# A change to a kernel

A Trainium2 kernel in Tile for eight cores. Each change is traced through the code before it is run; then its result is given, and at the end why.

## The inputs

From the reference program:

~~~python
kernel_name = 'mk_perceiver_d1_seqx_r4_e1e522'
~~~

The reference program's inputs, by name, type and shape, before any split over the cores:

~~~text
x: bfloat16 [64, 64, 256]
ctx_768: bfloat16 [64, 256, 192]
L0_xattn_Wv: bfloat16 [128, 256]
L0_xattn_bv: bfloat16 [128]
L0_xattn_Wt: bfloat16 [128, 192]
L0_xattn_bt: bfloat16 [128]
L0_attn_wq: bfloat16 [256, 256]
L0_attn_bq: bfloat16 [256]
L0_attn_wk: bfloat16 [256, 256]
L0_attn_bk: bfloat16 [256]
L0_attn_wv: bfloat16 [256, 256]
L0_attn_bv: bfloat16 [256]
L0_attn_wo: bfloat16 [256, 256]
L0_attn_bo: bfloat16 [256]
L0_ffn_router_w: bfloat16 [256, 14]
L0_ffn_w1: bfloat16 [14, 256, 512]
L0_ffn_b1: bfloat16 [14, 512]
L0_ffn_w2: bfloat16 [14, 512, 256]
L0_ffn_b2: bfloat16 [14, 256]
~~~

## The kernel

This version passes the check below. Parts that the changes do not touch are left out, as marked.

~~~python
from concourse import bass, mybir
from concourse.libnrt import PhysicalAddress, get_dma_mask_from_physical, logical_to_physical_core_id
BF = mybir.dt.bfloat16
F32 = mybir.dt.float32
I16 = mybir.dt.int16
U32 = mybir.dt.uint32
I32 = mybir.dt.int32
A = mybir.AluOpType
ACTF = mybir.ActivationFunctionType
X = mybir.AxisListType.X
ENG = mybir.EngineType
E = 14
NT = 4
PHASES = (((0, 1, 2, 3), 64, 7),)
PHASE_OF = {t: i for i, (tiles, _, _) in enumerate(PHASES) for t in tiles}
LN_EPS = 1e-5
ARMS = 128
def input_shard_spec():
    ax = ("core_a", "core_b", "hbm")
    return {"x": (ax, None, None), "ctx_768": (ax, None, None)}
HOPS = {"VV": 0.13, "AA": 0.15, "GG": 0.1, "PP": 0.0, "VA": 0.13, "VP": 0.17, "VG": 0.15, "PV": 0.2, "PA": 0.2, "PG": 0.2, "AV": 0.13, "AP": 0.2, "AG": 0.19}
SWITCH = 0.11
LEAD = 0.5
LOAD = 1.3
WINDOW = 0.04
BANKS = 7
FILL = 0.131
TICK = 3.413
BUSY = 1.75
class Bank:
    def __init__(self, shape, dt, name, long=False):
        self.shape, self.dt, self.name, self.long = shape, dt, name, long
        self.ap, self.users = None, 0
    def __getitem__(self, k):
        return self.ap[k]
    def rearrange(self, *a, **k):
        return self.ap.rearrange(*a, **k)
class Op:
    def __init__(self, num, engs, fn, banks, prio, rows, table, lat, cfg):
        self.num, self.engs, self.fn, self.banks, self.prio, self.rows, self.table, self.lat, self.cfg = num, engs, fn, banks, prio, rows, table, lat, cfg
        self.main = min(engs, key=engs.get)
        self.cost = min(engs.values())
        self.preds, self.succs, self.first = set(), [], 0.0
class Sched:
    def __init__(self, avail):
        self.avail = avail
        self.ops, self.writer, self.readers = [], {}, {}
        self.clock0, self.ticks0, self.prio, self.group = {}, {}, 0.0, (0, 0)
    def __call__(self, engs, cost, fn, r=(), w=(), prio=0.0, rows=1.0, table=None, lat=0.0, cfg="f"):
        banks = [b for b in dict.fromkeys((*r, *w)) if isinstance(b, Bank)]
        op = Op(len(self.ops), engs if isinstance(engs, dict) else {engs: cost}, fn, banks, prio + self.prio, rows, table, lat, cfg)
# ... lines 52 to 72 left out
    def plan(self, nudge):
        n = len(self.ops)
        level, end, start, eng_of = [0.0] * n, [None] * n, [0.0] * n, [None] * n
# ... lines 76 to 80 left out
        free = [(0.0, i) for i in range(BANKS)]
        clock = dict.fromkeys("PAVGXZ", 0.0)
        clock.update(self.clock0)
        ticks, table, cfg, held = dict(self.ticks0), "exp", "f", 0
# ... lines 85 to 87 left out
        def enter(o):
            est = {}
            for e in o.engs:
                est[e] = max([o.first] + [end[p.num] + HOPS.get(eng_of[p.num] + e, 0.2) for p in o.preds])
            ready[o] = est
        def pe(t, cost, rows):
            tick = int(t / TICK)
            slow = 1.0 if ticks.get(tick - 1, 0.0) >= BUSY else 1.6
            ticks[tick] = ticks.get(tick, 0.0) + rows * cost
            return cost * slow
# ... lines 98 to 174 left out
    def tail(self, end):
        store = 0.0
        for f in sorted(end[o.num] for o in self.last):
            store = max(store + 0.1, f + 3.18) + 1.28
        return store + 1.46
# ... lines 180 to 193 left out
def kernel(tc, ins, outs):
    nc = tc.nc
    V, ACT, PE, GP, SP = nc.vector, nc.scalar, nc.tensor, nc.gpsimd, nc.sync
# ... lines 197 to 201 left out
    ):
        def sb(shape, dt, name):
            return cst.tile(shape, dt, name=name)
        rot = {}
        def wk(shape, dt, name, t, n=2):
            k = (name, t % n)
            if k not in rot:
                rot[k] = sb(shape, dt, f"{name}_{t % n}")
            return rot[k]
# ... lines 211 to 213 left out
        for i, nm in enumerate(("wq", "wk", "wv", "wo")):
            avail[nm + "_n"] = 6.6 + 0.4 * i
        junk = sb([128, 256], BF, "junk")
        jp = ps.tile([128, 512], F32, name="jp", tag=f"bank{BANKS}")
        def filler(n):
            for _ in range(n):
                PE.matmul(jp[:, 0:256], junk[:, 0:128], junk[:], start=True, stop=True)
        eng = {"V": V, "A": ACT, "G": GP}
        def cp(e, dst, src):
            if e == "A":
                ACT.copy(dst, src)
            else:
                eng[e].tensor_copy(dst, src)
        def square(e, dst, src):
            if e == "A":
                ACT.activation(dst, src, ACTF.Square)
            else:
                eng[e].tensor_tensor(dst, src, src, A.mult)
        def cpb(e, dst, src, bias):
            if e == "A":
                ACT.activation(dst, src, ACTF.Identity, bias=bias, scale=1.0)
            else:
                eng[e].tensor_scalar(dst, src, bias, None, A.add)
        def load(table):
            ACT.preload_act_table_set({"exp": "natural_log_exp_and_others", "gelu": "gelu_and_others"}[table])
        do = Sched(avail)
# ... lines 240 to 248 left out
        ctx_all = sb([128, NT * 768], BF, "ctx_all")
# ... lines 250 to 254 left out
        wn = {}
        for i, nm in enumerate(("wq", "wk", "wv", "wo")):
            wn[nm] = wn_all[:, 512 * i:512 * i + 512].rearrange("p (c d) -> p c d", c=2)
            SP.dma_start(out=wn[nm], in_=ins["L0_attn_" + nm].rearrange("(c p) d -> p c d", p=128))
        rw = sb([128, 2, E], BF, "rw")
        b1n = sb([128, 512], BF, "b1n")
        b2n = sb([128, 256], BF, "b2n")
        GP.memset(b1n[:], 0.0)
        GP.memset(b2n[:], 0.0)
        SP.dma_start(out=rw[:], in_=ins["L0_ffn_router_w"].rearrange("(k p) e -> p k e", p=128))
        SP.dma_start(out=b1n[0:E, :], in_=ins["L0_ffn_b1"][:, :])
# ... lines 266 to 268 left out
        for g in range(7):
            e = slice(2 * g, 2 * g + 2)
            SP.dma_start(out=w1[:, e], in_=ins["L0_ffn_w1"][e].rearrange("e (k p) f -> p e k f", p=128))
        for g in range(7):
            e = slice(2 * g, 2 * g + 2)
            SP.dma_start(out=w2[:, e], in_=ins["L0_ffn_w2"][e].rearrange("e (k p) f -> p e k f", p=128))
        every = [sb([128, 8, 256], BF, f"every{t}") for t in range(NT)]
        ident = sb([128, 128], BF, "ident")
        iof = sb([128, 128], F32, "iof")
        pcol = sb([128, 1], F32, "pcol")
        rows = sb([4, 128], BF, "rows")
        epsc = sb([128, 1], F32, "epsc")
        vepsc = sb([128, 1], F32, "vepsc")
        tinyc = sb([128, 1], F32, "tinyc")
        ones = sb([128, 128], BF, "ones")
        wtT = sb([128, 4, 128], BF, "wtT")
        hv = sb([128, 8], F32, "hv")
        hm0 = sb([128, 8], F32, "hm0")
        hm = sb([128, 8], F32, "hm")
        bqh = sb([128, 2, 16], BF, "bqh")
        col1 = sb([128, 2], F32, "col1")
        bvrow = sb([128, 256], BF, "bvrow")
        borow = sb([128, 256], BF, "borow")
        wT = {nm: sb([128, 2, 16, 32] if nm in ("wq", "wk") else [128, 2, 256], BF, nm + "_T") for nm in wn}
        nmp = [sb([128, 4, 4, 32], BF, f"nmp{t}") for t in range(NT)]
        vz = [[sb([128, 16, 17], BF, f"vz{t}{b}") for b in range(2)] for t in range(NT)]
        upper = sb([128, 128], BF, "upper")
        identf = sb([128, 128], F32, "identf")
        io14 = sb([128, E], F32, "io14")
        ek = sb([128, E], BF, "ek")
        skf = [sb([128, E * n], I16, f"skf{i}") for i, (_, n, _) in enumerate(PHASES)]
        skp = [sb([128, -(-E // (128 // n))], F32, f"skp{i}") for i, (_, n, _) in enumerate(PHASES)]
        ohs = sb([128, E, 64], BF, "ohs")
        x3 = sb([128, NT, 256], F32, "x3")
        wgt = sb([128, NT], F32, "wgt")
        key = sb([128, NT], F32, "key")
        ohp = [sb([128, 128], BF, f"oh{t}") for t in range(NT)]
        oh = [o_[:, 0:E] for o_ in ohp]
        xn3 = [sb([128, 256], BF, f"xn3_{t}") for t in range(NT)]
        perm_all = sb([128, 3, 896], BF, "perm_all")
        perm = [perm_all[:, t] for t in range(3)] + [sb([128, E * PHASES[PHASE_OF[3]][1]], BF, "perm3")[:]]
        keyr = sb([128, NT, 128], I16, "keyr")
        x2 = [sb([128, 256], F32, f"x2_{t}") for t in range(NT)]
        colb = sb([128, 4], F32, "colb")
        bvc, btc = colb[:, 0:1], colb[:, 1:2]
        wvT = sb([128, 2, 128], BF, "wvT")
        vT = [sb([128, 128], BF, f"vT{t}") for t in range(NT)]
        vn2 = [sb([128, 1], F32, f"vn2_{t}") for t in range(NT)]
        xsT = [sb([128, 2, 896], BF, "xsT")]
        hid = [sb([128, 4, 896], BF, "hid")]
        permT = [sb([128, 7, 512], BF, "permT")]
        y = [sb([128, 7, 256], BF, "y")]
        cnt = sb([1, 1], I32, "cnt")
        keyb = sb([128, NT], F32, "keyb")
        skpb = sb([128, 1], F32, "skpb")
        ohT = sb([128, 512], BF, "ohT")
        fin = [sb([128, 256], BF, f"fin{t}") for t in range(NT)]
        with (
            tc.collective(replica_groups=[list(range(8))], shared_outs=[e_[:] for e_ in every], sems=NT) as cc,
        ):
          with tc.manual_schedule():
            ACT.preload_act_table_set("natural_log_exp_and_others")
            GP.iota(iof[:], [[1, 128]], base=0, channel_multiplier=0, allow_small_or_imprecise_dtypes=True)
            GP.iota(pcol[:], [[1, 1]], base=0, channel_multiplier=1, allow_small_or_imprecise_dtypes=True)
            GP.dma_start(out=rows[0:1, :], in_=ins["L0_xattn_bv"].unsqueeze(0))
            GP.dma_start(out=rows[1:2, :], in_=ins["L0_xattn_bt"].unsqueeze(0))
            GP.dma_start(out=rows[2:4, :], in_=ins["L0_attn_bq"].rearrange("(c p) -> c p", c=2))
            V.memset(junk[:], 0.5)
            V.memset(epsc[:], LN_EPS)
            V.memset(tinyc[:], 2.0 ** -63)
            V.memset(vepsc[:], 1e-8)
            V.memset(ones[:], 1.0)
            V.tensor_scalar(ident[:], iof[:], pcol[:], None, A.is_equal)
            for nm in ("wq", "wk"):
                V.memset(wT[nm][:, :, :, 16:32], 0.0)
            GP.iota(hv[:], [[-16, 8]], base=0, channel_multiplier=1, allow_small_or_imprecise_dtypes=True)
            GP.memset(bvrow[:], 0.0)
            GP.memset(borow[:], 0.0)
            GP.dma_start(out=bvrow[0:1, :], in_=ins["L0_attn_bv"].unsqueeze(0))
            GP.dma_start(out=borow[0:1, :], in_=ins["L0_attn_bo"].unsqueeze(0))
            filler(14)
            do.ticks0[0] = 2.0
            do.clock0.update(V=2.3, G=4.9, A=2.9, P=3.4)
            def c_hm():
                V.tensor_scalar(hm0[:], hv[:], 0.0, None, A.is_ge)
                V.scalar_tensor_tensor(hm[:], hv[:], 15.5, hm0[:], A.is_lt, A.mult)
                V.memset(bqh[:], 0.0)
                for i in range(2):
                    V.tensor_reduce(col1[:, i:i + 1], ident.rearrange("p (i d) -> p i d", d=32)[:, :, 16 + i], X, A.add)
            do("V", 0.5, c_hm, r=["ident", "hv"], w=["hm", "bqh", "col1"])
            for t in range(NT):
                do({"G": 0.46, "V": 0.28}, 0, lambda e, t=t: eng[e].memset(nmp[t][:], 0.0), w=[("nmp", t, i) for i in range(4)])
                def c_vz(e, t=t):
                    for b in range(2):
                        eng[e].memset(vz[t][b][:], 0.0)
                        eng[e].memset(vz[t][b][64 * b:64 * b + 64, :, 16:17], 1.0)
                do({"G": 1.05, "V": 0.85}, 0, c_vz, w=[("vz", t, 0), ("vz", t, 1)])
            def c_iotas():
                GP.iota(io14[:], [[1, E]], base=0, channel_multiplier=0, allow_small_or_imprecise_dtypes=True)
                GP.memset(ek[:], 0.0)
                GP.iota(ek[0:1, :], [[1024, E]], base=0, channel_multiplier=0, allow_small_or_imprecise_dtypes=True)
                for ph, (_, n, _) in enumerate(PHASES):
                    per = 128 // n
                    for i in range(per):
                        GP.iota(skp[ph][n * i:n * i + n, :], [[1024 * per, -(-E // per)]], base=1024 * i, channel_multiplier=1, allow_small_or_imprecise_dtypes=True)
            do("G", 0.45, c_iotas, w=["io14", "ek", "skp"])
            for t in range(NT):
                do({"G": 0.25, "V": 0.1}, 0, lambda e, t=t: eng[e].memset(ohp[t][:], 0.0), w=[("oh", t)])
            do({"G": 0.58, "V": 0.2}, 0, lambda e: eng[e].tensor_scalar(upper[:], iof[:], pcol[:], None, A.is_gt), w=["upper"])
            do({"G": 0.58, "V": 0.2}, 0, lambda e: eng[e].tensor_scalar(identf[:], iof[:], pcol[:], None, A.is_equal), w=["identf"])
            for i, (_, n, _) in enumerate(PHASES):
                do("G", 0.014 * n, lambda i=i, n=n: GP.iota(skf[i][:], [[1024, E], [1, n]], base=0, channel_multiplier=0, allow_small_or_imprecise_dtypes=True), w=[("skf", i)])
            do("G", 0.87, lambda: GP.tensor_copy(ohs[:], ident[:, 0:E].unsqueeze(2).to_broadcast([128, E, 64])), r=["ident"], w=["ohs"])
            def layernorm(src, dst, nm, t, rk, wkey):
                st = wk([128, 6], F32, "st" + nm, t, 4)
                mv = wk([128, 2], F32, "mv" + nm, t, 4)
                lv = wk([128, 1], F32, "lv" + nm, t, 4)
                rs = wk([128, 1], F32, "rs" + nm, t, 4)
                k = ("ln" + nm, t)
                do("V", 0.33, lambda: V.bn_stats(st[:], src), r=[rk], w=[(k, "st")])
                do("V", 0.08, lambda: V.bn_aggr(mv[:], st[:]), r=[(k, "st")], w=[(k, "mv")])
                do("A", 0.14, lambda: ACT.activation(lv[:], mv[:, 1:2], ACTF.Ln, bias=epsc[:], scale=1.0), r=[(k, "mv")], w=[(k, "lv")], table="exp")
                do("A", 0.14, lambda: ACT.activation(rs[:], lv[:], ACTF.Exp, scale=-0.5), r=[(k, "lv")], w=[(k, "rs")], table="exp")
                nb = wk([128, 1], F32, "nb" + nm, t, 4)
                def apply(e):
                    if e == "A":
                        ACT.activation(nb[:], mv[:, 0:1], ACTF.Copy, scale=-1.0)
                        ACT.activation(nb[:], nb[:], ACTF.Identity, scale=rs[:])
                        ACT.activation(dst, src, ACTF.Identity, bias=nb[:], scale=rs[:])
                    else:
                        eng[e].tensor_scalar(dst, src, mv[:, 0:1], rs[:], A.subtract, A.mult)
                do({"V": 0.26 if nm == "1" else 0.32, "A": 1.06}, 0, apply, r=[rk, (k, "mv"), (k, "rs")], w=[wkey])
            pw = Bank([128, 4, 128], BF, "pw")
            def f():
                for i in range(4):
                    PE.transpose(pw[:, i, :], wt_n[:, 128 * i:128 * i + 128], ident[:])
            do("P", 0.33, f, r=["xwt", "ident"], w=[pw])
            do({"V": 0.33, "A": 0.48}, 0, lambda e: cp(e, wtT[:], pw[:]), r=[pw], w=["wtT"])
            pv_ = Bank([128, 3, 128], BF, "pwv")
            def f():
                PE.transpose(pv_[:, 0, :], wv_n[:, 0:128], ident[:])
                PE.transpose(pv_[:, 1, :], wv_n[:, 128:256], ident[:])
            do("P", 0.13, f, r=["xwv", "ident"], w=[pv_])
            do("A", 0.27, lambda: ACT.copy(wvT[:], pv_[:, 0:2, :]), r=[pv_], w=["wvT"])
            pr_ = Bank([128, 4], BF, "prow")
            do("P", 0.03, lambda: PE.transpose(pr_[:], rows[:], ident[0:4, 0:4]), r=["rows", "ident"], w=[pr_], cfg="4")
            do("A", 0.06, lambda: ACT.copy(colb[:], pr_[:]), r=[pr_], w=["colb"])
            def load_w(nm):
                q = Bank([128, 2, 256], BF, "pw_" + nm)
                def f():
                    for k in range(2):
                        for c in range(2):
                            PE.transpose(q[:, k, c * 128:(c + 1) * 128], wn[nm][:, c, k * 128:(k + 1) * 128], ident[:])
                do("P", 0.24, f, r=[nm + "_n", "ident"], w=[q])
                if nm in ("wq", "wk"):
                    for k in range(2):
                        do("A", 0.27, lambda k=k: ACT.copy(wT[nm][:, k, :, 0:16], q[:, k].rearrange("p (h d) -> p h d", d=16)), r=[q], w=[(nm, k)])
                    if nm == "wk":
                        def f():
                            for c in range(2):
                                V.tensor_scalar(bqh[:, c, 8 * c:8 * c + 8], hm[:], colb[:, 2 + c:3 + c], None, A.mult)
                        do("V", 0.25, f, r=["hm", "colb"], w=["bqh"])
                        pb = Bank([128, 2, 16], F32, "pbq")
                        def f():
                            for k in range(2):
                                for c in range(2):
                                    PE.matmul(pb[:, k, :], wn["wk"][:, c, k * 128:(k + 1) * 128], bqh[:, c, :], start=c == 0, stop=c == 1)
                        do("P", 0.12, f, r=["bqh", "wk_n"], w=[pb])
                        do("V", 0.12, lambda: V.tensor_copy(wT["wk"][:, :, :, 17], pb[:]), r=[pb], w=[("wk", 0), ("wk", 1)])
                else:
                    do("A", 0.48, lambda: ACT.copy(wT[nm][:], q[:]), r=[q], w=[(nm, 0), (nm, 1)])
            def vproj(t):
                xn = wk([128, 256], BF, "xn1", t, 4)
                layernorm(xb[:, t, :], xn[:], "1", t, "x", ("xn1", t))
                p = Bank([128, 2, 128], BF, "pxn")
                def f():
                    for k in range(2):
                        PE.transpose(p[:, k, :], xn[:, k * 128:(k + 1) * 128], ident[:])
                do("P", 0.12, f, r=[("xn1", t), "ident"], w=[p])
                xnT = wk([128, 2, 128], BF, "xnT", t, 4)
                do({"V": 0.2, "A": 0.27}, 0, lambda e: cp(e, xnT[:], p[:]), r=[p], w=[("xnT", t)])
                vps = Bank([128, 128], F32, "vps")
                def f():
                    for k in range(2):
                        PE.matmul(vps[:], wvT[:, k, :], xnT[:, k, :], start=k == 0, stop=k == 1)
                do("P", 0.13, f, r=[("xnT", t), "wvT"], w=[vps])
                vsq = wk([128, 128], BF, "vsq", t, 4)
                do("A", 0.25, lambda: ACT.activation(vT[t][:], vps[:], ACTF.Identity, bias=bvc, scale=1.0), r=[vps, "colb"], w=[("vT", t)])
                do("V", 0.14, lambda: V.tensor_tensor(vsq[:], vT[t][:], vT[t][:], A.mult), r=[("vT", t)], w=[("vsq", t)])
                vp = Bank([128, 1], F32, "vn2p")
                do("P", 0.03, lambda: PE.matmul(vp[:], vsq[:], ones[:, 0:1], start=True, stop=True), r=[("vsq", t)], w=[vp])
                do("V", 0.07, lambda: V.tensor_copy(vn2[t][:], vp[:]), r=[vp], w=[("vn2", t)])
            def xattn(t):
                ctxf = ctxn[t]
                p = Bank([128, 2, 3, 128], BF, "pctx")
                def f():
                    for b in range(2):
                        for i in range(3):
                            lo = 2 * b * 192 + i * 128
                            PE.transpose(p[:, b, i, :], ctxf[:, lo:lo + 128], ident[:])
                do("P", 0.33, f, r=[f"ctx{t}", "ident"], w=[p])
                cT = wk([128, 2, 3, 128], BF, "cT", t)
                do({"V": 0.47, "A": 0.69}, 0, lambda e: cp(e, cT[:], p[:]), r=[p], w=[("cT", t % 2)])
                tp = Bank([128, 2, 2, 128], F32, "tp")
                def f():
                    PE.matmul(tp[:, :, 0, :], wtT[:, 0, :], cT[:, :, 0, :], start=True, stop=False)
                    PE.matmul(tp[:, :, 0, :], wtT[:, 1, :], cT[:, :, 1, :], start=False, stop=True)
                    PE.matmul(tp[:, :, 1, :], wtT[:, 2, :], cT[:, :, 1, :], start=True, stop=False)
                    PE.matmul(tp[:, :, 1, :], wtT[:, 3, :], cT[:, :, 2, :], start=False, stop=True)
                do("P", 0.44, f, r=[("cT", t % 2), "wtT"], w=[tp])
                tT = wk([128, 512], BF, "tT", t)
                tsq = wk([128, 512], BF, "tsq", t)
                dp = Bank([128, 2, 256], F32, "dp")
                for b in range(2):
                    cs = slice(256 * b, 256 * b + 256)
                    o = slice(64 * b, 64 * b + 64)
                    do("A", 0.36, lambda b=b, cs=cs: ACT.activation(tT[:, cs].rearrange("p (q r) -> p q r", r=4), tp.rearrange("p a c (b q) -> p b q (a c)", b=2)[:, b],
                                                             ACTF.Identity, bias=btc, scale=1.0), r=[tp, "colb"], w=[("tT", t % 2, b)])
                    do({"V": 0.21, "G": 0.6, "A": 0.33}, 0, lambda e, cs=cs: square(e, tsq[:, cs], tT[:, cs]), r=[("tT", t % 2, b)], w=[("tsq", t % 2, b)])
                    def f(cs=cs, o=o, b=b):
                        PE.matmul(dp[o, 0, :], vT[t][:, 64 * b:64 * b + 64], tT[:, cs], start=True, stop=True)
                        PE.matmul(dp[o, 1, :], ones[:, 0:64], tsq[:, cs], start=True, stop=True)
                    do("P", 0.2, f, r=[("tsq", t % 2, b), ("tT", t % 2, b), ("vT", t)], w=[dp], lat=0.06, cfg="h")
                lg = wk([128, 256], F32, "lg", t)
                rd = cs_ = lg
                do("A", 0.45, lambda: ACT.activation(lg[:], dp[:, 1, :], ACTF.Ln, bias=tinyc[:], scale=vn2[t][:]), r=[dp, ("vn2", t)], w=[("lg", t % 2)], table="exp")
                do("A", 0.31, lambda: ACT.activation(rd[:], lg[:], ACTF.Exp, scale=-0.5), w=[("lg", t % 2)], table="exp")
                do("V", 0.34, lambda: V.scalar_tensor_tensor(cs_[:], rd[:], 1e8, dp[:, 0, :], A.min, A.mult), r=[dp], w=[("lg", t % 2)])
                do({"G": 0.64, "V": 0.34}, 0, lambda e: eng[e].tensor_tensor(x2[t][:], cs_[:], xb[:, t, :], A.add), r=[("lg", t % 2), "x"], w=[("x2", t)])
            def attn(t):
                t2 = t % 2
                xn = wk([128, 256], BF, "xn2", t)
                layernorm(x2[t][:], xn[:], "2", t, ("x2", t), ("xn2", t2))
                px = Bank([128, 2, 128], BF, "pxn2")
                def f():
                    for k in range(2):
                        PE.transpose(px[:, k, :], xn[:, k * 128:(k + 1) * 128], ident[:])
                do("P", 0.13, f, r=[("xn2", t2)], w=[px])
                xT = wk([128, 2, 128], BF, "xn2T", t, 4)
                do({"V": 0.2, "A": 0.27}, 0, lambda e: cp(e, xT[:], px[:]), r=[px], w=[("xn2T", t)])
                pr, qk = {}, {}
                for nm in ("q", "k"):
                    p = pr[nm] = Bank([128, 4, 128], F32, "pj" + nm, long=nm == "q")
                    def f(p=p, nm=nm):
                        w = wT["w" + nm].rearrange("p k h d -> p k (h d)")
                        for c in range(4):
                            for k in range(2):
                                PE.matmul(p[:, c, :], w[:, k, c * 128:(c + 1) * 128], xT[:, k, :], start=c + k == 0, stop=(c == 3 and k == 1))
                    do("P", 0.53, f, r=[("xn2T", t), ("w" + nm, 0), ("w" + nm, 1)], w=[p])
                    qk[nm] = wk([128, 4, 128], BF, nm + "1", t, 4)
                    do({"A": 0.57, "V": 0.66}, 0, lambda e, p=p, nm=nm: cpb(e, qk[nm][:], p[:], col1[:, 1:2] if nm == "q" else col1[:, 0:1]), r=[p, "col1"], w=[(nm + "1", t)])
                q1, kT, n_ = qk["q"], qk["k"], nmp[t]
                pv = Bank([128, 16, 16], F32, "pv")
                def f():
                    PE.matmul(pv[:], ones[:], bvrow[:], start=True, stop=False)
                    for k in range(2):
                        PE.matmul(pv[:], xT[:, k, :], wT["wv"][:, k, :], start=False, stop=k == 1)
                do("P", 0.42, f, r=[("xn2T", t), ("wv", 0)], w=[pv])
                v = wk([128, 16, 16], F32, "v", t, 4)
                do({"A": 0.27, "V": 0.34}, 0, lambda e: cp(e, v[:], pv[:]), r=[pv], w=[("v", t)])
                for i in range(4):
                    r = slice(32 * i, 32 * i + 32)
                    sp = Bank([128, 4, 64], F32, "sp")
                    def f(r=r, sp=sp):
                        for c in range(4):
                            for b in range(2):
                                o = slice(64 * b, 64 * b + 64)
                                PE.matmul(sp[o, c, :], q1[r, c, o], kT[r, c, o], start=True, stop=True)
                    do("P", 0.09, f, r=[("q1", t), ("k1", t)], w=[sp], rows=0.2, lat=0.16, cfg="s")
                    do("V", 0.34, lambda i=i, sp=sp: V.tensor_reduce(n_[:, :, i, 16], sp[:], X, A.max, negate=True), r=[sp], w=[("nmp", t, i)])
                def f():
                    for c in range(4):
                        PE.matmul(pr["q"][:, c, :], n_[:, c].rearrange("p i d -> p (i d)"), ident[:], start=False, stop=True, skip_group_check=True)
                do("P", 0.28, f, r=[("nmp", t, i) for i in range(4)], w=[pr["q"]])
                q2 = wk([128, 4, 128], BF, "q2", t)
                do({"A": 0.57, "V": 0.66}, 0, lambda e: cpb(e, q2[:], pr["q"][:], col1[:, 1:2]), r=[pr["q"]], w=[("q2", t2)])
                vz0, vz1 = vz[t]
                for b in range(2):
                    o = slice(64 * b, 64 * b + 64)
                    do({"G": 0.36, "V": 0.2, "A": 0.3}, 0, lambda e, o=o, b=b: cp(e, vz[t][b][o, :, 0:16], v[o]), r=[("v", t)], w=[("vz", t, b)])
                vv = wk([128, 16, 16], F32, "vv", t)
                do({"G": 0.69, "V": 0.34, "A": 0.3}, 0, lambda e: square(e, vv[:], v[:]), r=[("v", t)], w=[("vv", t2)])
                vn = wk([128, 16], F32, "vn", t)
                rvn = wk([128, 16], F32, "rvn", t)
                do("V", 0.35, lambda: V.tensor_reduce(vn[:], vv[:], X, A.add), r=[("vv", t2)], w=[("vn", t2)])
                def f(e):
                    if e == "A":
                        ACT.activation(rvn[:], vn[:], ACTF.Identity, bias=vepsc[:], scale=1.0)
                    else:
                        eng[e].tensor_scalar(rvn[:], vn[:], 1e-8, None, A.add)
                do({"V": 0.07, "A": 0.2, "G": 0.2}, 0, f, r=[("vn", t2)], w=[("vne", t2), ("rvn", t2)])
                do("V", 0.17, lambda: V.reciprocal(rvn[:], rvn[:]), r=[("vne", t2)], w=[("rvn", t2)])
                op = Bank([128, 16, 17], F32, "op", long=True)
                PT = wk([128, 4, 4, 64], BF, "PT", t, 4)
                for i in range(4):
                    r = slice(32 * i, 32 * i + 32)
                    st = Bank([128, 4, 64], F32, "st")
                    def f(r=r, st=st):
                        for c in range(4):
                            for b in range(2):
                                o = slice(64 * b, 64 * b + 64)
                                PE.matmul(st[o, c, :], kT[r, c, o], q2[r, c, o], start=True, stop=True)
                    do("P", 0.09, f, r=[("k1", t), ("q2", t2)], w=[st], rows=0.2, lat=0.16, cfg="s")
                    do("A", 0.27, lambda i=i, st=st: ACT.activation(PT[:, i], st[:], ACTF.Exp, scale=0.25), r=[st], w=[("PT", t, i)], table="exp")
                    def f(i=i):
                        for c in range(4):
                            h = 4 * c + i
                            for b in range(2):
                                PE.matmul(op[64 * b:64 * b + 64, h, :], PT[:, i, c, :], (vz0, vz1)[b][:, h, :], start=True, stop=True)
                    do("P", 0.17, f, r=[("PT", t, i), ("vz", t, 0), ("vz", t, 1)], w=[op, ("av", t)], rows=0.2, cfg="h")
                ov = wk([128, 16, 16], F32, "ov", t)
                al = wk([128, 16], F32, "al", t)
                rs = wk([128, 16], F32, "rs", t)
                w_ = wk([128, 16, 16], F32, "w_", t)
                u_ = ov
                o_ = wk([128, 16, 16], BF, "o_", t)
                os_ = ctx_all[:, 768 * t2:768 * t2 + 544].bitcast(F32).rearrange("p (h d) -> p h d", d=17)
                do({"A": 0.33, "V": 0.36}, 0, lambda e: cp(e, os_, op[:]), r=[op], w=[("os", t2), f"ctx{t2}"])
                do({"V": 0.34, "G": 0.68}, 0, lambda e: eng[e].tensor_tensor(ov[:], os_[:, :, 0:16], v[:], A.mult), r=[("os", t2), ("v", t)], w=[("ov", t2)])
                do("V", 0.34, lambda: V.tensor_reduce(al[:], ov[:], X, A.add), r=[("ov", t2)], w=[("al0", t2), ("al", t2)])
                do("V", 0.08, lambda: V.tensor_tensor(al[:], al[:], rvn[:], A.mult), r=[("al0", t2), ("rvn", t2)], w=[("al", t2)])
                do({"G": 0.58, "V": 0.34}, 0, lambda e: eng[e].tensor_tensor(w_[:], v[:], al.unsqueeze(2).to_broadcast([128, 16, 16]), A.mult), r=[("al", t2), ("v", t)], w=[("w_", t2)])
                do("V", 0.17, lambda: V.reciprocal(rs[:], os_[:, :, 16]), r=[("os", t2)], w=[("rs", t2)])
                do({"V": 0.34, "G": 0.68}, 0, lambda e: eng[e].tensor_tensor(u_[:], os_[:, :, 0:16], w_[:], A.subtract), r=[("os", t2), ("w_", t2)], w=[("u_", t2), ("ov", t2)])
                do({"V": 0.34, "G": 0.58}, 0, lambda e: eng[e].tensor_tensor(o_[:], u_[:], rs.unsqueeze(2).to_broadcast([128, 16, 16]), A.mult), r=[("u_", t2), ("ov", t2), ("rs", t2)], w=[("o_", t2)])
                of = o_.rearrange("p a b -> p (a b)")
                po = Bank([128, 2, 128], BF, "poT")
                def f():
                    for k in range(2):
                        PE.transpose(po[:, k, :], of[:, k * 128:(k + 1) * 128], ident[:])
                do("P", 0.13, f, r=[("o_", t2)], w=[po])
                oT = wk([128, 2, 128], BF, "oT", t)
                do({"A": 0.27, "V": 0.2}, 0, lambda e: cp(e, oT[:], po[:]), r=[po], w=[("oT", t2)])
                pw_ = Bank([128, 256], F32, "pwo")
                def f():
                    PE.matmul(pw_[:], ones[:], borow[:], start=True, stop=False)
                    for k in range(2):
                        PE.matmul(pw_[:], oT[:, k, :], wT["wo"][:, k, :], start=False, stop=k == 1)
                do("P", 0.42, f, r=[("oT", t2), ("wo", 0)], w=[pw_])
                do("V", 0.34, lambda: V.tensor_tensor(x3[:, t, :], pw_[:], x2[t][:], A.add), r=[pw_, ("x2", t)], w=[("x3", t)])
                layernorm(x3[:, t, :], xn3[t][:], "3", t, ("x3", t), ("xn3", t))
            def route(t):
                t2 = t % 2
                px = Bank([128, 2, 128], BF, "pxn3")
                def f():
                    for k in range(2):
                        PE.transpose(px[:, k, :], xn3[t][:, k * 128:(k + 1) * 128], ident[:])
                do("P", 0.13, f, r=[("xn3", t)], w=[px])
                xT = wk([128, 2, 128], BF, "x3T", t)
                do({"A": 0.27, "V": 0.2}, 0, lambda e: cp(e, xT[:], px[:]), r=[px], w=[("x3T", t2)])
                pl = Bank([128, E], F32, "plg")
                def f():
                    for k in range(2):
                        PE.matmul(pl[:], xT[:, k, :], rw[:, k, :], start=k == 0, stop=k == 1)
# ... lines 623 to 630 left out
                do("V", 0.14, lambda: V.tensor_scalar(oh[t], io14[:], ix[:, 0:1], None, A.is_equal), r=[("ix", t2), "io14"], w=[("oh", t)])
                do({"V": 0.07, "G": 0.2}, 0, lambda e: eng[e].tensor_scalar(ngm[:], mx[:, 0:1], -1.0, None, A.mult), r=[("mx", t2)], w=[("ngm", t2)])
# ... lines 633 to 635 left out
                def f():
                    PE.matmul(pc[:], ones[:], ek[:], start=True, stop=False)
                    for u in before:
                        PE.matmul(pc[:], ones[:], oh[u], start=False, stop=False)
                    PE.matmul(pc[:], upper[:], oh[t], start=False, stop=True)
                do("P", 0.12, f, r=[("oh", u) for u in before + [t]] + ["ek", "upper"], w=[pc])
                kk = wk([128, E], F32, "kk", t)
                do("V", 0.09, lambda: V.scalar_tensor_tensor(kk[:], pc[:], 0.0, oh[t], A.add, A.mult, accum_out=key[:, t:t + 1]), r=[pc, ("oh", t)], w=[("key", t)])
                do({"V": 0.37, "G": 1.1}, 0, lambda e: eng[e].tensor_scalar(perm[t], skf[ph][:], key[:, t:t + 1], None, A.is_equal), r=[("key", t), ("skf", ph)], w=[("perm", t)])
# ... lines 645 to 649 left out
                do({"G": 0.35, "V": 0.2}, 0, lambda e: eng[e].tensor_scalar(kb[:], iof[:], 0.0, key[:, t:t + 1], A.mult, A.add), r=[("key", t)], w=[("kb", t2)])
# ... lines 651 to 689 left out
                def f():
                    for t in tiles:
                        PE.matmul(pn[:], ones[:], oh[t], start=t == tiles[0], stop=t == tiles[-1])
                do("P", 0.06, f, r=[("oh", t) for t in tiles], w=[pn], prio=10.0)
                do("V", 0.1, lambda: V.tensor_reduce(cnt[:], pn[0:1, :], X, A.max), r=[pn], w=["cnt"], prio=10.0)
# ... lines 695 to 700 left out
                            do("P", 0.24, lambda p=p, t=t, k=k, gs=gs: PE.matmul(p[:], xn3[t][:, k * 128:(k + 1) * 128], perm[t][:, gs], start=t == tiles[0], stop=t == tiles[-1]),
                               r=[("xn3", t), ("perm", t), ("av", tiles[-1])], w=[p])
# ... lines 703 to 709 left out
                        def f(p=p, f_=f_, g=g):
                            for i in range(per_bank):
                                e = per_bank * g + i
                                for k in range(2):
                                    PE.matmul(p[:, i, :], w1[:, e, k, f_ * 128:(f_ + 1) * 128], xsT[ph][:, k, e * n:(e + 1) * n], start=False, stop=(i == per_bank - 1 and k == 1))
# ... lines 715 to 718 left out
                    do("V", 0.06 + 0.05 * len(tiles), lambda s=s: V.tensor_scalar(permT[ph][:, s, :], keyf[:, toks], skp[ph][:, s:s + 1], None, A.is_equal),
                       r=[("keyr", t) for t in tiles] + ["skp"], w=[("permT", ph, s)] + own_wn)
# ... lines 721 to 725 left out
                    def f(p=p, experts=experts):
                        for f_ in range(4):
                            for i, e in enumerate(experts):
                                PE.matmul(p[n * i:n * i + n, :], hid[ph][:, f_, e * n:(e + 1) * n], w2[:, e, f_, :], start=f_ == 0, stop=f_ == 3)
                    do("P", 0.52, f, r=[("hid", ph, f_, g) for f_ in range(4) for g in sorted({e // per_bank for e in experts})], w=[p], cfg="h")
                    do({"A": 0.27, "V": 0.34}, 0, lambda e, p=p, s=s: cp(e, y[ph][0:rows[s], s, :], p[0:rows[s], :]), r=[p, ("permT", ph, 0)], w=[("y", ph, s)])
                do("X", 0.3, lambda: overflow(ph), r=["gate"] + [("keyr", t) for t in tiles] + [("wgt", t) for t in tiles] + [("xsT", ph, k, g) for k in range(2) for g in range(nb)],
                   w=[("x3", t) for t in tiles] + ctx_keys, prio=10.0)
# ... lines 734 to 741 left out
                        def f(p=p, pts=pts, ss=ss):
                            for s in ss:
                                PE.matmul(p[:], permT[ph][0:rows[s], s, pts], y[ph][0:rows[s], s, :], start=False, stop=s == ns - 1)
                        do("P", 0.131 * len(ss), f, r=[("permT", ph, s) for s in ss] + [("y", ph, s) for s in ss], w=[p], prio=0.3 * (NT - t))
                    do("V", 0.4, lambda p=p, t=t: V.scalar_tensor_tensor(fin[t][:], p[:], wgt[:, t:t + 1], x3[:, t, :], A.mult, A.add), r=[p, ("wgt", t), ("x3", t)], w=[("fin", t)])
# ... lines 747 to 792 left out
            do.emit(plan, lambda b, i: ps.tile(b.shape, b.dt, name=b.name, tag=f"bank{i}"), filler, load)
# ... lines 794 to 798 left out
                def phys(r):
                    return logical_to_physical_core_id(base + r, arm.node_id_4, trn_type="TRN2")
# ... lines 801 to 814 left out
~~~

## The check

Each version is built for the chip and then run in the instruction-level simulator with its race detector on. The run must end, and the outputs must be finite and agree with the reference within bounds. A version can fail by a data race, a semaphore race, a deadlock, NaN or inf, wrong values, a read of memory that it has not written, or a refusal by the build. The simulator fills memory that was never written with NaN and refuses most reads of bytes that still belong to an earlier tile. Tile gives a tile its slot at its first write; tiles of one tag take their slots in the order in which the code first writes them, while other ready work may be reordered; a deadlock over slots is found when the kernel is built. The race detector takes semaphore waits and drains, with what follows from them, as order. Queue order serves between TensorE's matmuls and transposes, except in the row-tile case below; on another engine it does not order a compute instruction's write after an earlier compute instruction's read, whatever the distance. It also counts as data races, when nothing orders them, two engines on one PSUM bank and 32-partition quadrant, reads included; two matmuls from different row tiles of one tiling mode into one bank and quadrant; and two Pool instructions in which different Q7 cores both read or both write the same 16 partitions, the cores being counted from each operand's start partition. A wait on an engine's compute instruction covers its earlier compute instructions. Most reads of SBUF or PSUM bytes last written under another tensor's name are refused, padding included.

## Change 1, to the kernel above

~~~diff
--- before.py
+++ after.py
@@ -14,7 +14,7 @@
 PHASES = (((0, 1, 2, 3), 64, 7),)
 PHASE_OF = {t: i for i, (tiles, _, _) in enumerate(PHASES) for t in tiles}
 LN_EPS = 1e-5
-ARMS = 128
+ARMS = 256
 def input_shard_spec():
     ax = ("core_a", "core_b", "hbm")
     return {"x": (ax, None, None), "ctx_768": (ax, None, None)}
@@ -286,12 +286,12 @@
         hm0 = sb([128, 8], F32, "hm0")
         hm = sb([128, 8], F32, "hm")
         bqh = sb([128, 2, 16], BF, "bqh")
-        col1 = sb([128, 2], F32, "col1")
+        col1 = sb([128, 1], F32, "col1")
         bvrow = sb([128, 256], BF, "bvrow")
         borow = sb([128, 256], BF, "borow")
         wT = {nm: sb([128, 2, 16, 32] if nm in ("wq", "wk") else [128, 2, 256], BF, nm + "_T") for nm in wn}
-        nmp = [sb([128, 4, 4, 32], BF, f"nmp{t}") for t in range(NT)]
-        vz = [[sb([128, 16, 17], BF, f"vz{t}{b}") for b in range(2)] for t in range(NT)]
+        nmp = [sb([128, 4, 4], BF, f"nmp{t}") for t in range(NT)]
+        vz = [[sb([128, 17, 16], BF, f"vz{t}{b}") for b in range(2)] for t in range(NT)]
         upper = sb([128, 128], BF, "upper")
         identf = sb([128, 128], F32, "identf")
         io14 = sb([128, E], F32, "io14")
@@ -353,15 +353,13 @@
                 V.tensor_scalar(hm0[:], hv[:], 0.0, None, A.is_ge)
                 V.scalar_tensor_tensor(hm[:], hv[:], 15.5, hm0[:], A.is_lt, A.mult)
                 V.memset(bqh[:], 0.0)
-                for i in range(2):
-                    V.tensor_reduce(col1[:, i:i + 1], ident.rearrange("p (i d) -> p i d", d=32)[:, :, 16 + i], X, A.add)
+                V.tensor_reduce(col1[:], ident.rearrange("p (i d) -> p i d", d=32)[:, :, 17], X, A.add)
             do("V", 0.5, c_hm, r=["ident", "hv"], w=["hm", "bqh", "col1"])
             for t in range(NT):
-                do({"G": 0.46, "V": 0.28}, 0, lambda e, t=t: eng[e].memset(nmp[t][:], 0.0), w=[("nmp", t, i) for i in range(4)])
                 def c_vz(e, t=t):
                     for b in range(2):
                         eng[e].memset(vz[t][b][:], 0.0)
-                        eng[e].memset(vz[t][b][64 * b:64 * b + 64, :, 16:17], 1.0)
+                        eng[e].memset(vz[t][b][64 * b:64 * b + 64, 16, :], 1.0)
                 do({"G": 1.05, "V": 0.85}, 0, c_vz, w=[("vz", t, 0), ("vz", t, 1)])
             def c_iotas():
                 GP.iota(io14[:], [[1, E]], base=0, channel_multiplier=0, allow_small_or_imprecise_dtypes=True)
@@ -418,7 +416,10 @@
                 def f():
                     for k in range(2):
                         for c in range(2):
-                            PE.transpose(q[:, k, c * 128:(c + 1) * 128], wn[nm][:, c, k * 128:(k + 1) * 128], ident[:])
+                            w = wn[nm][:, c, k * 128:(k + 1) * 128]
+                            if nm == "wo":
+                                w = wn[nm][:, c, :].rearrange("p (h d) -> p d h", d=16)[:, 8 * k:8 * k + 8, :]
+                            PE.transpose(q[:, k, c * 128:(c + 1) * 128], w, ident[:])
                 do("P", 0.24, f, r=[nm + "_n", "ident"], w=[q])
                 if nm in ("wq", "wk"):
                     for k in range(2):
@@ -435,6 +436,8 @@
                                     PE.matmul(pb[:, k, :], wn["wk"][:, c, k * 128:(k + 1) * 128], bqh[:, c, :], start=c == 0, stop=c == 1)
                         do("P", 0.12, f, r=["bqh", "wk_n"], w=[pb])
                         do("V", 0.12, lambda: V.tensor_copy(wT["wk"][:, :, :, 17], pb[:]), r=[pb], w=[("wk", 0), ("wk", 1)])
+                elif nm == "wv":
+                    do("A", 0.48, lambda: ACT.copy(wT[nm].rearrange("p k (d h) -> p k h d", d=16), q.rearrange("p k (h d) -> p k h d", d=16)), r=[q], w=[(nm, 0), (nm, 1)])
                 else:
                     do("A", 0.48, lambda: ACT.copy(wT[nm][:], q[:]), r=[q], w=[(nm, 0), (nm, 1)])
             def vproj(t):
@@ -506,9 +509,9 @@
                 do("P", 0.13, f, r=[("xn2", t2)], w=[px])
                 xT = wk([128, 2, 128], BF, "xn2T", t, 4)
                 do({"V": 0.2, "A": 0.27}, 0, lambda e: cp(e, xT[:], px[:]), r=[px], w=[("xn2T", t)])
-                pr, qk = {}, {}
+                qk = {}
                 for nm in ("q", "k"):
-                    p = pr[nm] = Bank([128, 4, 128], F32, "pj" + nm, long=nm == "q")
+                    p = Bank([128, 4, 128], F32, "pj" + nm)
                     def f(p=p, nm=nm):
                         w = wT["w" + nm].rearrange("p k h d -> p k (h d)")
                         for c in range(4):
@@ -516,15 +519,15 @@
                                 PE.matmul(p[:, c, :], w[:, k, c * 128:(c + 1) * 128], xT[:, k, :], start=c + k == 0, stop=(c == 3 and k == 1))
                     do("P", 0.53, f, r=[("xn2T", t), ("w" + nm, 0), ("w" + nm, 1)], w=[p])
                     qk[nm] = wk([128, 4, 128], BF, nm + "1", t, 4)
-                    do({"A": 0.57, "V": 0.66}, 0, lambda e, p=p, nm=nm: cpb(e, qk[nm][:], p[:], col1[:, 1:2] if nm == "q" else col1[:, 0:1]), r=[p, "col1"], w=[(nm + "1", t)])
+                    do({"A": 0.57, "V": 0.66}, 0, lambda e, p=p, nm=nm: cpb(e, qk[nm][:], p[:], col1[:]) if nm == "q" else cp(e, qk[nm][:], p[:]), r=[p, "col1"], w=[(nm + "1", t)])
                 q1, kT, n_ = qk["q"], qk["k"], nmp[t]
                 pv = Bank([128, 16, 16], F32, "pv")
                 def f():
-                    PE.matmul(pv[:], ones[:], bvrow[:], start=True, stop=False)
+                    PE.matmul(pv[:], ones[:], bvrow.rearrange("p (h d) -> p d h", d=16), start=True, stop=False)
                     for k in range(2):
                         PE.matmul(pv[:], xT[:, k, :], wT["wv"][:, k, :], start=False, stop=k == 1)
                 do("P", 0.42, f, r=[("xn2T", t), ("wv", 0)], w=[pv])
-                v = wk([128, 16, 16], F32, "v", t, 4)
+                v = wk([128, 16, 16], BF, "v", t, 4)
                 do({"A": 0.27, "V": 0.34}, 0, lambda e: cp(e, v[:], pv[:]), r=[pv], w=[("v", t)])
                 for i in range(4):
                     r = slice(32 * i, 32 * i + 32)
@@ -535,22 +538,16 @@
                                 o = slice(64 * b, 64 * b + 64)
                                 PE.matmul(sp[o, c, :], q1[r, c, o], kT[r, c, o], start=True, stop=True)
                     do("P", 0.09, f, r=[("q1", t), ("k1", t)], w=[sp], rows=0.2, lat=0.16, cfg="s")
-                    do("V", 0.34, lambda i=i, sp=sp: V.tensor_reduce(n_[:, :, i, 16], sp[:], X, A.max, negate=True), r=[sp], w=[("nmp", t, i)])
-                def f():
-                    for c in range(4):
-                        PE.matmul(pr["q"][:, c, :], n_[:, c].rearrange("p i d -> p (i d)"), ident[:], start=False, stop=True, skip_group_check=True)
-                do("P", 0.28, f, r=[("nmp", t, i) for i in range(4)], w=[pr["q"]])
-                q2 = wk([128, 4, 128], BF, "q2", t)
-                do({"A": 0.57, "V": 0.66}, 0, lambda e: cpb(e, q2[:], pr["q"][:], col1[:, 1:2]), r=[pr["q"]], w=[("q2", t2)])
+                    do("V", 0.34, lambda i=i, sp=sp: V.tensor_reduce(n_[:, :, i], sp[:], X, A.max, negate=True), r=[sp], w=[("nmp", t, i)])
                 vz0, vz1 = vz[t]
                 for b in range(2):
                     o = slice(64 * b, 64 * b + 64)
-                    do({"G": 0.36, "V": 0.2, "A": 0.3}, 0, lambda e, o=o, b=b: cp(e, vz[t][b][o, :, 0:16], v[o]), r=[("v", t)], w=[("vz", t, b)])
-                vv = wk([128, 16, 16], F32, "vv", t)
-                do({"G": 0.69, "V": 0.34, "A": 0.3}, 0, lambda e: square(e, vv[:], v[:]), r=[("v", t)], w=[("vv", t2)])
+                    do({"G": 0.36, "V": 0.14, "A": 0.3}, 0, lambda e, o=o, b=b: cp(e, vz[t][b][o, 0:16, :], v[o]), r=[("v", t)], w=[("vz", t, b)])
+                vv = wk([128, 16, 16], BF, "vv", t)
+                do({"G": 0.69, "V": 0.21, "A": 0.3}, 0, lambda e: square(e, vv[:], v[:]), r=[("v", t)], w=[("vv", t2)])
                 vn = wk([128, 16], F32, "vn", t)
                 rvn = wk([128, 16], F32, "rvn", t)
-                do("V", 0.35, lambda: V.tensor_reduce(vn[:], vv[:], X, A.add), r=[("vv", t2)], w=[("vn", t2)])
+                do("V", 0.35, lambda: V.tensor_reduce(vn[:], vv.rearrange("p d h -> p h d"), X, A.add), r=[("vv", t2)], w=[("vn", t2)])
                 def f(e):
                     if e == "A":
                         ACT.activation(rvn[:], vn[:], ACTF.Identity, bias=vepsc[:], scale=1.0)
@@ -558,39 +555,51 @@
                         eng[e].tensor_scalar(rvn[:], vn[:], 1e-8, None, A.add)
                 do({"V": 0.07, "A": 0.2, "G": 0.2}, 0, f, r=[("vn", t2)], w=[("vne", t2), ("rvn", t2)])
                 do("V", 0.17, lambda: V.reciprocal(rvn[:], rvn[:]), r=[("vne", t2)], w=[("rvn", t2)])
-                op = Bank([128, 16, 17], F32, "op", long=True)
+                op = Bank([128, 17, 16], F32, "op", long=True)
                 PT = wk([128, 4, 4, 64], BF, "PT", t, 4)
                 for i in range(4):
                     r = slice(32 * i, 32 * i + 32)
-                    st = Bank([128, 4, 64], F32, "st")
+                    st = Bank([128, 4, 64], F32, "st", long=True)
                     def f(r=r, st=st):
                         for c in range(4):
                             for b in range(2):
                                 o = slice(64 * b, 64 * b + 64)
-                                PE.matmul(st[o, c, :], kT[r, c, o], q2[r, c, o], start=True, stop=True)
-                    do("P", 0.09, f, r=[("k1", t), ("q2", t2)], w=[st], rows=0.2, lat=0.16, cfg="s")
+                                PE.matmul(st[o, c, :], kT[r, c, o], q1[r, c, o], start=c == 0, stop=False)
+                    do("P", 0.09, f, r=[("k1", t), ("q1", t)], w=[st], rows=0.2, cfg="s")
+                    def f(i=i, st=st):
+                        for c in range(4):
+                            for b in range(2):
+                                o = slice(64 * b, 64 * b + 64)
+                                PE.matmul(st[o, c, :], n_[o, c, i:i + 1].to_broadcast([64, 64]), ident[o, o], start=False, stop=c == 3)
+                    do("P", 0.133, f, r=[("nmp", t, i)], w=[st], rows=0.25, lat=0.06, cfg="h")
                     do("A", 0.27, lambda i=i, st=st: ACT.activation(PT[:, i], st[:], ACTF.Exp, scale=0.25), r=[st], w=[("PT", t, i)], table="exp")
                     def f(i=i):
                         for c in range(4):
                             h = 4 * c + i
                             for b in range(2):
-                                PE.matmul(op[64 * b:64 * b + 64, h, :], PT[:, i, c, :], (vz0, vz1)[b][:, h, :], start=True, stop=True)
+                                PE.matmul(op[64 * b:64 * b + 64, :, h], PT[:, i, c, :], (vz0, vz1)[b][:, :, h], start=True, stop=True)
                     do("P", 0.17, f, r=[("PT", t, i), ("vz", t, 0), ("vz", t, 1)], w=[op, ("av", t)], rows=0.2, cfg="h")
-                ov = wk([128, 16, 16], F32, "ov", t)
+                os_ = wk([128, 17, 16], BF, "os", t, 4)
+                ov = wk([128, 16, 16], BF, "ov", t)
                 al = wk([128, 16], F32, "al", t)
-                rs = wk([128, 16], F32, "rs", t)
-                w_ = wk([128, 16, 16], F32, "w_", t)
-                u_ = ov
+                alb = wk([128, 16], BF, "alb", t)
+                rs = wk([128, 16], BF, "rs", t)
+                w_ = wk([128, 16, 16], BF, "w_", t)
+                u_ = wk([128, 16, 16], BF, "u_", t)
                 o_ = wk([128, 16, 16], BF, "o_", t)
-                os_ = ctx_all[:, 768 * t2:768 * t2 + 544].bitcast(F32).rearrange("p (h d) -> p h d", d=17)
-                do({"A": 0.33, "V": 0.36}, 0, lambda e: cp(e, os_, op[:]), r=[op], w=[("os", t2), f"ctx{t2}"])
-                do({"V": 0.34, "G": 0.68}, 0, lambda e: eng[e].tensor_tensor(ov[:], os_[:, :, 0:16], v[:], A.mult), r=[("os", t2), ("v", t)], w=[("ov", t2)])
-                do("V", 0.34, lambda: V.tensor_reduce(al[:], ov[:], X, A.add), r=[("ov", t2)], w=[("al0", t2), ("al", t2)])
-                do("V", 0.08, lambda: V.tensor_tensor(al[:], al[:], rvn[:], A.mult), r=[("al0", t2), ("rvn", t2)], w=[("al", t2)])
-                do({"G": 0.58, "V": 0.34}, 0, lambda e: eng[e].tensor_tensor(w_[:], v[:], al.unsqueeze(2).to_broadcast([128, 16, 16]), A.mult), r=[("al", t2), ("v", t)], w=[("w_", t2)])
-                do("V", 0.17, lambda: V.reciprocal(rs[:], os_[:, :, 16]), r=[("os", t2)], w=[("rs", t2)])
-                do({"V": 0.34, "G": 0.68}, 0, lambda e: eng[e].tensor_tensor(u_[:], os_[:, :, 0:16], w_[:], A.subtract), r=[("os", t2), ("w_", t2)], w=[("u_", t2), ("ov", t2)])
-                do({"V": 0.34, "G": 0.58}, 0, lambda e: eng[e].tensor_tensor(o_[:], u_[:], rs.unsqueeze(2).to_broadcast([128, 16, 16]), A.mult), r=[("u_", t2), ("ov", t2), ("rs", t2)], w=[("o_", t2)])
+                def each(a):
+                    return a.unsqueeze(1).to_broadcast([128, 16, 16])
+                do({"A": 0.33, "V": 0.36}, 0, lambda e: cp(e, os_[:], op[:]), r=[op], w=[("os", t)])
+                do({"V": 0.21, "G": 0.68}, 0, lambda e: eng[e].tensor_tensor(ov[:], os_[:, 0:16], v[:], A.mult), r=[("os", t), ("v", t)], w=[("ov", t2)])
+                do("V", 0.34, lambda: V.tensor_reduce(al[:], ov.rearrange("p d h -> p h d"), X, A.add), r=[("ov", t2)], w=[("al", t2)])
+                do("V", 0.08, lambda: V.tensor_tensor(alb[:], al[:], rvn[:], A.mult), r=[("al", t2), ("rvn", t2)], w=[("alb", t2)])
+                do({"G": 0.68, "V": 0.21}, 0, lambda e: eng[e].tensor_tensor(w_[:], v[:], each(alb), A.mult), r=[("alb", t2), ("v", t)], w=[("w_", t2)])
+                def recip():
+                    with nc.allow_low_precision("softmax sums, rounded as the probabilities are"):
+                        V.reciprocal(rs[:], op[:, 16, :])
+                do("V", 0.17, recip, r=[op], w=[("rs", t2)])
+                do({"V": 0.21, "G": 0.68}, 0, lambda e: eng[e].tensor_tensor(u_[:], os_[:, 0:16], w_[:], A.subtract), r=[("os", t), ("w_", t2)], w=[("u_", t2)])
+                do({"V": 0.21, "G": 0.68}, 0, lambda e: eng[e].tensor_tensor(o_[:], u_[:], each(rs), A.mult), r=[("u_", t2), ("rs", t2)], w=[("o_", t2)])
                 of = o_.rearrange("p a b -> p (a b)")
                 po = Bank([128, 2, 128], BF, "poT")
                 def f():
~~~

### Trace

1. The diff, in order.
 - `ARMS` goes from 128 to 256.
 - `col1` becomes [128,1]; `nmp` becomes [128,4,4]; `vz` becomes [128,17,16].
 - `c_hm` does one reduce, over column 17 of each 32; the `nmp` memsets go; the ones of `vz` move to row 16.
 - `load_w`: `wo` is transposed through a (d h) view; `wv` is copied out into (d h) order.
 - `attn`: `pr` goes and pj banks are no longer long; k takes a plain copy; `bvrow` is read as (d h); `v` is BF.
 - The max goes to `n_[:, :, i]`; the four matmuls into `pr["q"]` and `q2` go.
 - `st` is long, takes `q1`, and gets a second op that adds `n_`.
 - `op` is [128,17,16], written with stride 16. `os_` gets its own tile, `alb` and `u_` are new, `ov`, `rs` and `w_` become BF, and `reciprocal` reads `op` from PSUM.

2. `ARMS`. Every use is in left-out lines. No printed line depends on it.

3. `col1`. `ident.rearrange("p (i d) -> p i d", d=32)[:, :, 17]` is [128,4], and the X reduce gives [128,1]: 1 where p mod 32 is 17. Row 17 of q is that 1, because `V.memset(wT[nm][:, :, :, 16:32], 0.0)` zeroes its weights. Row 17 of k is bq·wk from `wT["wk"][:, :, :, 17]`. The bias term survives. Row 16 is zero in both, as its weights stay zero and no constant is added. Row 16 carried only the old max.

4. `nmp` without a memset: is everything read also written? Trips i=0..3 write `n_[:, :, i]`, 4 elements each, 16 in all, on 128 partitions. The add for i reads `n_[o, c, i:i+1]` only, under key `("nmp", t, i)`. Each byte read has its writer.

5. Does the new add give the right value? The `sp` scores are [query, c, key], so `n_` is -max per query. In `PE.matmul(st[o, c, :], n_[o, c, i:i+1].to_broadcast([64, 64]), ident[o, o], ...)`, out[m,n] = Σ_k n_[k]·ident[k,n] = n_[n] for every key row m. `st` is [key, query], so the max of query n lands in column n. The BF rounding of the max is as before, and a shift that is the same for all keys cancels in the softmax.

6. PSUM bits in `st`. Trip c=0, b=0 has start and clears quadrants 0 and 1; c=0, b=1 clears quadrants 2 and 3. Trips c=1..3 have start=False on clear bits and overwrite. The second op comes after all eight and finds its bits set, so it adds. The Trainium skill's PSUM page gives exactly this: the zero region is the bank times the written quadrants. The closing flag is on c==3 for each b. The `w2` matmuls also keep two groups open in different partition halves of one bank.

7. Row tiles in `st`. Score matmuls sit on PE rows 32i (32 rows, 64 columns); the add sits on rows 64b (64 rows). With i=0, b=1, rows 0-31 and rows 64-127 both write partitions 64-127 of one bank. Is that the counted race? The rule names different row tiles of one tiling mode. These differ in tile height, hence in mode. Within the score op, one bank sees only row tile 32i; within the add, each quadrant sees only row tile 64b. The counted conflict does not occur. The remaining doubt is that queue order is excepted across row tiles and that the skill does not say what a mode change orders.

8. Operands of the add. Both are BF, start at partition 0 or 64, K=64, M=64, with the output at the same start. The stationary step is 0, and 64 columns take no fast weight load.

9. `PE.transpose(q[...], w, ident[:])` with `w` of shape [128,8,16], steps 1 and 16. Columns come out as (d,h), d from 8k to 8k+7, 128 of them. This matches `of`, whose chunk k is d=8k..8k+7 by 16 heads. A stationary operand with two free dims fits the access pattern form. Whether the builder demands a flat shape is not printed; this is a new form.

10. `wv`. The source view (p k h d) and the destination view of (d h) are both [128,2,16,16]; `wT["wv"]` ends in (d h). `bvrow.rearrange("p (h d) -> p d h", d=16)` matches, so `pv` and `v` are [p, d, h]. `vv.rearrange("p d h -> p h d")` reduces over d, giving `vn` per head. `each(alb)` broadcasts over d.

11. `vz`. `c_vz` zeroes the whole tile, then puts ones at `[64b.., 16, :]`. The copy fills `[o, 0:16, :]` from `v[o]`. Reads `[:, :, h]` take 17 elements of stride 16, all written.

12. `op` is 17·16·4 = 1088 bytes, one bank. Each head's matmul has start and stop and never accumulates, so clearing other heads' bits loses no data. Row 16 holds the sums, positive because the maximal term is near 1.

13. `recip` on V reads `op` while `cp(e, os_[:], op[:])` may run on A. Reads of one bank by two engines collide. Does anything order them? Tile's bank tracking serializes any same-bank pair of two engines within a tensor, reads included, so a semaphore is emitted even if the scheduler's own record sees only two readers.

14. Low precision. `recip` is wrapped in `nc.allow_low_precision`. The reduces with add write `col1`, `vn` and `al`, all F32; the reduce into `n_` is a max. The other BF outputs are elementwise.

15. Buffers. `os` has four slots keyed by t; `al`, `alb`, `ov`, `w_`, `u_`, `rs`, `o_` have two, keyed t2, each with its reader declared. The `u_` op no longer overwrites `ov`. `q1` has four slots, so its longer life is safe. `os_` leaves `ctx_all`, dropping a writer of `ctx{t2}`; `xattn` still declares its reads. Space: `q2`, `nmp` and the F32 tiles shrink by more than `os`, `u_` and `alb` add.

16. Banks. Each `st` is now long and waits for an `sp` bank, and `op` waits on later `st` banks. Could seven banks fill? The `held` rule in `plan` is left out; no printed line shows a cycle.

17. Values. `u_` subtracts BF operands, with error near 2^-8 of the attention output, which was rounded to BF in `o_` anyway. The effect on expert choice is small but not nil.

18. Weighing. No certain fault is found. The riskiest access is the add into `st` from 64-row tiles over 32-row scores, closed by the difference in tiling mode. Next come the three-dim transpose operand, bank pressure and BF rounding. The forecast is a pass.

Verdict before the run: it passes the check (chance of passing: 68 in 100).

### Result

The version was refused by the build.

~~~text
AssertionError: matmul: the stationary operand (lhsT) lowers to [[2048, 128], [1, 8], [16, 16]], which must be a [K, M] pattern with exactly one free dimension (got 3 dims including the partition dim); slice or rearrange lhsT so its free dims merge (the compiler back end: "RHS AP can only have one free dimension")
~~~

## Trying a fix

The message refuses a stationary operand of pattern [[2048, 128], [1, 8], [16, 16]]. The 2048 is one row of `wn_all`, four weights of 512; [1, 8] is d with step 1 and [16, 16] is h with step 16. Only the new `wo` view in `load_w`, `"p (h d) -> p d h"` cut to eight d, has this form. Step 1 is inside step 16, so the two dims cannot merge into one. Step 9 left this form open. The repair must give `PE.transpose` 128 adjacent columns already in (d, h) order. A copy of `wo` into its own tile does that once per kernel and keeps the layout of `o_`. The other printed stationary operands, the stride-0 `n_` included, have one free dim; `bvrow` is a moving operand.

~~~diff
--- before.py
+++ after.py
@@ -413,13 +413,14 @@
             do("A", 0.06, lambda: ACT.copy(colb[:], pr_[:]), r=[pr_], w=["colb"])
             def load_w(nm):
+                src, src_key = wn[nm], nm + "_n"
+                if nm == "wo":
+                    src, src_key = sb([128, 2, 256], BF, "wo_p"), "wo_p"
+                    do({"A": 0.48, "V": 0.6}, 0, lambda e: cp(e, src.rearrange("p c (d h) -> p c h d", d=16), wn[nm].rearrange("p c (h d) -> p c h d", d=16)), r=[nm + "_n"], w=[src_key])
                 q = Bank([128, 2, 256], BF, "pw_" + nm)
                 def f():
                     for k in range(2):
                         for c in range(2):
-                            w = wn[nm][:, c, k * 128:(k + 1) * 128]
-                            if nm == "wo":
-                                w = wn[nm][:, c, :].rearrange("p (h d) -> p d h", d=16)[:, 8 * k:8 * k + 8, :]
-                            PE.transpose(q[:, k, c * 128:(c + 1) * 128], w, ident[:])
-                do("P", 0.24, f, r=[nm + "_n", "ident"], w=[q])
+                            PE.transpose(q[:, k, c * 128:(c + 1) * 128], src[:, c, k * 128:(k + 1) * 128], ident[:])
+                do("P", 0.24, f, r=[src_key, "ident"], w=[q])
                 if nm in ("wq", "wk"):
                     for k in range(2):
~~~

Each `wo` transpose now reads 128 adjacent columns of `wo_p`, whose chunk k holds d = 8k..8k+7 by 16 heads, as `of` does. The tile costs 1024 bytes per partition, less than the change frees. The new operation is ordered by the keys `wo_n` and `wo_p`. What the refusal may have hidden weighs more: the stride-0 operand, the change of row tiles inside one `st` bank, seven banks with long `st`, and rounding in BF. Chance of passing: 60 in 100.

The patched version passed the check.

The run confirms that the build accepts the flat `wo_p` slices and, in the simulator, that the outputs agree; the patched version was not run on a chip. The patch cures the fault. It costs an extra copy and 1024 bytes per partition, and makes the `wo` transposes wait for that copy. Writing `o_` in (h, d) order is another place to mend.

"Step 1 is inside step 16" is false: d, step 1, is the outer dim. "The repair must give `PE.transpose` 128 adjacent columns already in (d, h) order" is too strict: the operand needs one free dim, and its order needs only to match that of `o_`. "once per kernel" guesses at left-out calls of `load_w`.

## Why change 1 failed

The rule comes from the message: lhsT must have exactly one free dimension, and `PE.transpose` takes its data as lhsT. Two free dims, each longer than 1, merge only where the outer step equals the inner count times the inner step. For d outside h that asks for 16·16 = 256, and the view has 1. Before the change `wn[nm][:, c, k * 128:(k + 1) * 128]` gave adjacent columns, so the question did not arise.

On a chip. The build refuses this version, so no program exists and nothing reaches a chip.

The trace in hindsight. Step 9 went wrong. It worked out "[128,8,16], steps 1 and 16", noted that it was "a new form" and that the builder's demand was not printed, and still took it that "A stationary operand with two free dims fits the access pattern form".

Every other stationary operand printed reduces to one free dim, such as the old `n_[:, c].rearrange("p i d -> p (i d)")` and `w` flattened by `"p k h d -> p k (h d)"`. In the printed matmuls and transposes, views whose free dims do not merge appear otherwise only as moving operands, such as `cT[:, :, 0, :]`, or as outputs, such as `tp[:, :, 0, :]`. That contrast was there to be seen before the run.

Step 18 then ranked this operand below the row-tile question and called no fault certain. The other new stationary view, `n_[o, c, i:i+1].to_broadcast([64, 64])`, has one free dim of step 0 and stays in the patched version, which passed.

To carry over. When a change hands a rearranged view to the stationary side of a matmul or transpose without a DoubleRow `perf_mode`, write out its step and count pairs and check that the free dims merge into one; if they do not, the build refuses it.
